# A change to a kernel

A Trainium2 kernel in Tile. Each change is traced through the code before it is run; then its result is given, and at the end why.

## The inputs

From the reference program:

~~~python
kernel_name = 'mk_decoder_postln_d1_seqx_r8_bf5c67'
~~~

The reference program's inputs, by name, type and shape:

~~~text
x: float32 [8, 256, 128]
ctx_1024: float32 [8, 256, 128]
L0_attn_ln_g: float32 [128]
L0_attn_ln_b: float32 [128]
L0_attn_W_up1: float32 [256, 128]
L0_attn_conv_w: float32 [256, 1, 4]
L0_attn_conv_b: float32 [256]
L0_attn_W_ll: float32 [288, 256]
L0_attn_b_ll: float32 [288]
L0_attn_A_log: float32 [256, 16]
L0_attn_W_up2: float32 [256, 128]
L0_attn_W_down: float32 [128, 256]
L0_attn_b_down: float32 [128]
L0_xattn_ln_l_w: float32 [128]
L0_xattn_ln_l_b: float32 [128]
L0_xattn_ln_c_w: float32 [128]
L0_xattn_ln_c_b: float32 [128]
L0_xattn_Wq: float32 [128, 1024]
L0_xattn_Wkv: float32 [128, 2048]
L0_xattn_Wo: float32 [1024, 128]
L0_xattn_bo: float32 [128]
L0_ffn_Wqkv: float32 [6, 128, 3072]
L0_ffn_q_scale: float32 [6, 64]
L0_ffn_k_scale: float32 [6, 64]
L0_ffn_Wo: float32 [6, 1024, 128]
L0_ffn_ln_g: float32 [6, 128]
L0_ffn_ln_b: float32 [6, 128]
L0_ffn_W1: float32 [6, 128, 682]
L0_ffn_b1: float32 [6, 682]
L0_ffn_W2: float32 [6, 341, 128]
L0_ffn_b2: float32 [6, 128]
~~~

## The kernel

This version passes the check below. Parts that the changes do not touch are left out, as marked.

~~~python
from contextlib import ExitStack
import numpy as np
import concourse.bass as bass
import concourse.tile as tile
from concourse import mybir
from concourse._compat import with_exitstack
FP = mybir.dt.float32
AF = mybir.ActivationFunctionType
ALU = mybir.AluOpType
AX = mybir.AxisListType
P = 128
B, S, D = 8, 256, 128
NPAIR = B // 2
TP = 2 * S
EPS = 1e-5
DI, NS, KC = 256, 16, 4
H, HD = 16, 64
INNER = H * HD
NHB = INNER // P
CLIP = 11.0
DEPTH = 6
W = 32
NW = S // W
QK_SCALE = 8.0
DFF = int(D * 4 * 2 / 3)
FB = [(0, 128), (128, 128), (256, DFF - 256)]
NEG = -1.0e30
_COLS = [
# ... lines 29 to 32 left out
_OFF, NCOL = {}, 0
# ... lines 34 to 37 left out
def decoder_kernel(ctx: ExitStack, tc: tile.TileContext, a: dict, out: bass.AP):
    nc = tc.nc
    V, A, G, T = nc.vector, nc.scalar, nc.gpsimd, nc.tensor
    keep = ctx.enter_context(tc.tile_pool(name="keep", bufs=1))
    xp = ctx.enter_context(tc.tile_pool(name="xp", bufs=2))
    lnp = ctx.enter_context(tc.tile_pool(name="lnp", bufs=2))
    banks = []
    def psum(name, waits="pool"):
        return tc.tile_pool(name=name, bufs=2, space=bass.MemoryType.PSUM, reuse_waits=waits)
    def ps_big(name):
        return banks[-1].tile([P, 1024], FP, tag="big", name=name)
    def ps_s(name):
        return banks[-1].tile([P, 512], FP, tag="s", name=name)
    def ps_o(name):
        return banks[-1].tile([P, 512], FP, tag="o", name=name)
    def ps_two(name):
        return banks[-1].tile([P, 2, 512], FP, tag="two", name=name, bufs=1)
    t_in0 = keep.tile([P, 4, D], FP, name="t_in0")
    nc.sync.dma_start(out=t_in0, in_=a["x"][0:2].rearrange("b (c q) d -> q (b c) d", q=P))
    ident = keep.tile([P, P], FP, name="ident")
    nc.scalar.dma_start(out=ident, in_=a["c_ident"])
    cols = keep.tile([P, NCOL], FP, name="cols")
    nc.scalar.dma_start(out=cols, in_=a["cols"])
    mean_w = keep.tile([P, P], FP, name="mean_w")
    G.memset(mean_w, 1.0 / D)
    eps_t = keep.tile([P, 1], FP, name="eps_t")
    G.memset(eps_t, EPS)
    tiny = keep.tile([P, 2], FP, name="tiny")
    for i, v in enumerate((-1e-24, 1e-24)):
        G.memset(tiny[:, i : i + 1], v)
    def col(name, i=0, n=P):
        o = _OFF[name] + i
        return cols[:n, o : o + 1]
    table = []
    def with_table(f, *args, **kw):
        with tc.issue_after(table[-1].ins) if table else ExitStack():
            return f(*args, **kw)
    logs = []
    def load_table(name="natural_log_exp_and_others"):
        late = name == "exp_and_others" and logs
        with tc.issue_after(logs[-1].ins) if late else ExitStack():
            table.append(tc.keep_in_program_order(A.preload_act_table_set(name)))
    def inv_root(dst, src, bias=0.0):
        logs.append(with_table(A.activation, dst, src, AF.Ln, bias=bias))
        return with_table(A.activation, dst, dst, AF.Exp, scale=-0.5)
    def layernorm_steps(x, dst, g=None, b=None, view=lambda t: t, fine=False, wide=True):
        n = x.shape[1]
        mu = ps_s("ln_mu")[:, :n]
        T.matmul(mu, lhsT=mean_w, rhs=x, start=True, stop=True)
        if fine:
            yield
        xc = lnp.tile([P, TP], FP, name="ln_xc")[:, :n]
        V.tensor_tensor(xc, x, mu, ALU.subtract)
        sq = lnp.tile([P, TP], FP, name="ln_sq")[:, :n]
# ... lines 92 to 103 left out
        else:
# ... lines 105 to 110 left out
            rs = lnp.tile([P, 4], FP, name="ln_rs")
# ... lines 112 to 124 left out
    def layernorm(*args):
        for _ in layernorm_steps(*args):
            pass
    def turned_tokens(t):
        tp = ps_s("t_ps")
        for j in range(4):
            T.transpose(tp[:, j * P : (j + 1) * P], t[:, j, :], ident)
        return tp
    def layernorm_tokens(t, on_act=False):
        st = lnp.tile([P, 4, 6], FP, name="bn_st")
        mv = lnp.tile([P, 4, 2], FP, name="bn_mv")
# ... lines 136 to 138 left out
        rs = lnp.tile([P, 4], FP, name="ln_rs")
# ... lines 140 to 151 left out
    def one_by_one(*gens):
        for g in gens:
            yield from g
    def new_x(p):
        return xp.tile([P, TP], FP, tag=f"x{p}", name=f"x{p}")
    x1 = [None] * NPAIR
    early2 = ctx.enter_context(ExitStack())
    w2p = early2.enter_context(tc.tile_pool(name="s2w", bufs=1))
    right2 = ctx.enter_context(ExitStack())
    pools2 = [right2.enter_context(tc.tile_pool(name="s2a", bufs=1, side="right"))]
    w2, first = {}, {}
    def load2():
        for name, src in (("wq", a["L0_xattn_Wq"]), ("wkv", a["L0_xattn_Wkv"])):
            w2[name] = w2p.tile([P, src.shape[1]], FP, name=name)
            nc.sync.dma_start(out=w2[name], in_=src)
        w2["wo"] = w2p.tile([P, NHB, D], FP, name="wo2")
        nc.sync.dma_start(
            out=w2["wo"], in_=a["L0_xattn_Wo"].rearrange("(k p) e -> p k e", p=P)
        )
# ... lines 171 to 181 left out
        def leave():
            dst, o, scale = out.pop(0)
            A.activation(dst, o, AF.Copy, scale=scale)
        for i, (dst, w, src, scale) in enumerate(work):
# ... lines 186 to 197 left out
    def project(p, got):
        wq, wkv = w2["wq"], w2["wkv"]
        sp = pools2[0]
        t_in = sp.tile([P, 4, D], FP, name="t_in")
# ... lines 202 to 208 left out
        cn = sp.tile([P, TP], FP, name="cn")
        A.activation(cn, turned_tokens(t_in), AF.Identity, bias=col("ctx_b"), scale=col("ctx_w"))
        yield
        la = sp.tile([P, TP], FP, name="la")
# ... lines 213 to 215 left out
        sp = pools2[p % 2]
        qT = sp.tile([P, NHB, TP], FP, name="qT2", bufs=1)
        kT = sp.tile([P, NHB, TP], FP, name="kT2", bufs=1)
        v = sp.tile([P, 4, INNER], FP, name="v2", bufs=1)
# ... lines 220 to 248 left out
    with (
        psum("ps1") as ps1, tc.tile_pool(name="s1w", bufs=1) as wp,
        tc.tile_pool(name="s1", bufs=2) as sp, tc.tile_pool(name="s1d", bufs=2, space=bass.MemoryType.DRAM) as dp,
    ):
        banks.append(ps1)
        load_table()
        def load_x(p):
            t_in = sp.tile([P, 4, D], FP, name="t_in", bufs=1)
            nc.sync.dma_start(
                out=t_in, in_=a["x"][2 * p : 2 * p + 2].rearrange("b (c q) d -> q (b c) d", q=P)
            )
            return t_in
        w_up1 = wp.tile([P, DI], FP, name="w_up1")
        nc.sync.dma_start(out=w_up1, in_=a["w_up1T"])
        w_ll = wp.tile([P, 2, DI + 2 * NS], FP, name="w_ll")
        nc.sync.dma_start(out=w_ll, in_=a["w_llT"].rearrange("(k p) e -> p k e", p=P))
        w_up2 = wp.tile([P, DI], FP, name="w_up2")
        nc.sync.dma_start(out=w_up2, in_=a["w_up2T"])
        w_dn = wp.tile([P, 2, D], FP, name="w_dn")
        nc.sync.dma_start(out=w_dn, in_=a["w_downT"].rearrange("(k p) e -> p k e", p=P))
        aa = wp.tile([P, 2 * NS], FP, name="aa")
        ia = wp.tile([P, 2 * NS], FP, name="ia")
        iaT = wp.tile([NS, 2, P], FP, name="iaT")
        def decay():
            with_table(A.activation, aa, cols[:, _OFF["a_log"] : _OFF["a_log"] + 2 * NS], AF.Exp)
            V.tensor_scalar(aa, aa, -1.0, None, ALU.mult)
            V.reciprocal(ia, aa)
        def turn_decay():
            i_ps = ps_s("i_ps")
            for h in range(2):
                T.transpose(i_ps[:NS, h * P : (h + 1) * P], ia[:, h * NS : (h + 1) * NS], ident)
            A.copy(iaT.rearrange("n h p -> n (h p)"), i_ps[:NS, : 2 * P])
        w_tap = wp.tile([P, 2, KC, P], FP, name="w_tap")
# ... lines 282 to 295 left out
        half_b = wp.tile([P, 2], FP, name="half_b")
        V.tensor_scalar(half_b, cols[:, _OFF["conv_b"] : _OFF["conv_b"] + 2], 0.5, None, ALU.mult)
        V.tensor_scalar(w_up2, w_up2, 0.5, None, ALU.mult)
        twice = wp.tile([P, P], FP, name="twice")
        V.tensor_scalar(twice, ident, 2.0, None, ALU.mult)
        xns = [wp.tile([P, 2, KC - 1 + S], FP, name=f"xn{i}") for i in range(2)]
        for t in xns:
            G.memset(t[:, :, 0 : KC - 1], 0.0)
        wzs = [wp.tile([P, 2, 1 + S], FP, name=f"wz{i}") for i in range(4)]
        for t in wzs:
            G.memset(t[:, :, 0:1], 0.0)
        def two(t):
            return t.rearrange("p (b s) -> p b s", b=2)
        exps = []
        def behind_exps():
            return tc.issue_after(exps[-1].ins) if exps else ExitStack()
        def pre(p, got, t_in=None):
# ... lines 313 to 337 left out
            for h in range(2):
                m = sp.tile([P, TP], FP, tag=f"xm{h}", name="xm")
# ... lines 340 to 351 left out
            bc_sb = sp.tile([2 * NS, TP], FP, name="bc", bufs=1)
            with behind_exps():
                A.activation(bc_sb, bc_ps[: 2 * NS], AF.Identity, bias=col("b_bc", 0, 2 * NS))
            bc = dp.tile([2 * NS, TP], FP, name="bc_dram")
            nc.scalar.dma_start(out=bc, in_=bc_sb)
            cb = sp.tile([NS, TP], FP, name="cb", bufs=1)
            got.update(bc=bc, bc_sb=bc_sb, cb=cb, b_ps=[])
            def step_of(h):
                d_ps = ps_s("d_ps")
                for k in range(2):
                    T.matmul(
                        d_ps, lhsT=w_ll[:, k, h * P : (h + 1) * P], rhs=xm[k],
                        start=(k == 0), stop=(k == 1),
                    )
                return d_ps
            def softplus(h, d_ps):
                e = sp.tile([P, TP], FP, name="ez")
                with behind_exps():
                    A.activation(e, d_ps, AF.Abs, bias=col("b_dt", h))
                z = sp.tile([P, TP], FP, name="z", bufs=1)
# ... lines 372 to 377 left out
                t = sp.tile([P, TP], FP, tag=f"dt{h}", name="dt")
                (G if p else V).tensor_tensor(t, z, e, ALU.add)
                dt.append(t)
            for h in range(2):
                d_ps = step_of(h)
                t = ps1.tile([P, TP], FP, tag="ab", name="b_ps")
# ... lines 384 to 390 left out
        def post(p, x, gate, y):
            pool, *tags = (sp, "yg0", "yg1", "r") if p < NPAIR - 1 else (pools2[0], "cn", "la", "ct")
            yg = []
            for h in range(2):
                t = pool.tile([P, TP], FP, tag=tags[h], name="yg")
# ... lines 396 to 403 left out
            r = pool.tile([P, TP], FP, tag=tags[2], name="r", bufs=1)
# ... lines 405 to 407 left out
        def minus_bc(c):
            c_ps = ps_s("c_ps")
            T.matmul(
                c_ps[:NS], lhsT=ident[: 2 * NS, NS : 2 * NS], rhs=c["bc_sb"], start=True, stop=True
            )
            return c_ps
        def stored_bc(c, c_ps):
            V.scalar_tensor_tensor(c["cb"], c_ps[:NS], -1.0, c["bc_sb"][:NS], ALU.mult, ALU.mult)
        def gate_products(p, c):
            c["g_ps"] = []
            for h in range(2):
                c["g_ps"].append(ps_s("g_ps"))
                T.matmul(
                    c["g_ps"][h], lhsT=w_up2[:, h * P : (h + 1) * P],
                    rhs=xns[p % 2][:, :, KC - 1 :], start=True, stop=True,
                )
        def gate_tanhs(c):
            for h in range(2):
                g = sp.tile([P, TP], FP, tag=f"gate{h}", name="gate")
                with_table(A.activation, g, c["g_ps"][h], AF.Tanh)
                c["gate"].append(g)
        def gates(c):
            for g, g_ps in zip(c["gate"], c["g_ps"]):
                V.scalar_tensor_tensor(g, g, 1.0, g_ps, ALU.add, ALU.mult)
        def prepare(p, c, n):
# ... lines 433 to 437 left out
            elif n == 4:
                A.copy(c["x"], c["tp"])
                st = lnp.tile([P, 4, 6], FP, name="bn_st")
                mv = c["mv"] = lnp.tile([P, 4, 2], FP, name="bn_mv")
# ... lines 442 to 444 left out
            elif n == 5:
                t, mv = c["t_in"], c["mv"]
                rs = lnp.tile([P, 4], FP, name="ln_rs")
                inv_root(rs, mv[:, :, 1], eps_t)
                V.scalar_tensor_tensor(mv[:, :, 0], mv[:, :, 0], -1.0, rs, ALU.mult, ALU.mult)
                for j in range(4):
                    A.activation(
                        t[:, j, :], t[:, j, :], AF.Identity, bias=mv[:, j, 0:1],
                        scale=rs[:, j : j + 1],
                    )
                c["tp"] = turned_tokens(t)
            elif n == 6:
                xn = xns[p % 2][:, :, KC - 1 :]
                A.activation(xn, two(c["tp"]), AF.Identity, bias=col("ssm_b"), scale=col("ssm_g"))
                c["acc"] = [ps_s("conv") for h in range(2)]
                for h in range(2):
# ... lines 461 to 465 left out
            elif n in (7, 8, 9):
                if n > 7:
                    m, h = c["xm"][n - 8], n - 8
                    V.scalar_tensor_tensor(m, c["acc"][h], half_b[:, h : h + 1], m, ALU.add, ALU.mult)
                if n == 7:
                    load_table("exp_and_others")
                if n < 9:
                    h = n - 7
                    m = sp.tile([P, TP], FP, tag=f"xm{h}", name="xm")
                    with_table(A.activation, m, c["acc"][h], AF.Tanh, bias=half_b[:, h : h + 1])
                    A.activation(m, m, AF.Identity, bias=1.0)
                    c["xm"].append(m)
                else:
                    c["bc_ps"] = ps_s("bc_ps")
                    for k in range(2):
                        T.matmul(
                            c["bc_ps"][: 2 * NS], lhsT=w_ll[:, k, DI:], rhs=c["xm"][k],
                            start=(k == 0), stop=(k == 1),
                        )
            elif n == 10:
                bc_sb = c["bc_sb"] = sp.tile([2 * NS, TP], FP, name="bc", bufs=1)
                A.activation(
                    bc_sb, c["bc_ps"][: 2 * NS], AF.Identity, bias=col("b_bc", 0, 2 * NS)
                )
                c["bc"] = dp.tile([2 * NS, TP], FP, name="bc_dram")
                nc.scalar.dma_start(out=c["bc"], in_=bc_sb)
                gate_products(p, c)
            elif n == 11:
                gate_tanhs(c)
            elif n == 12:
                gates(c)
                load_table()
                c["cb"] = sp.tile([NS, TP], FP, name="cb", bufs=1)
                c["c_ps"] = minus_bc(c)
                c["d_ps"] = dt_product(c, 0)
            elif n == 13:
                stored_bc(c, c["c_ps"])
                c["ze"] = softplus(0, c["d_ps"])
                c["d_ps"] = dt_product(c, 1)
            elif n == 14:
                dt_sum(c, 0)
                c["ze"] = softplus(1, c["d_ps"])
            elif n == 15:
                dt_sum(c, 1)
        def dt_product(c, h):
            d_ps = ps_s("d_ps")
            for k in range(2):
                T.matmul(
                    d_ps, lhsT=w_ll[:, k, h * P : (h + 1) * P], rhs=c["xm"][k],
                    start=(k == 0), stop=(k == 1),
                )
            return d_ps
        def softplus(h, d_ps):
            e = sp.tile([P, TP], FP, name="ez")
            A.activation(e, d_ps, AF.Abs, bias=col("b_dt", h))
            z = sp.tile([P, TP], FP, name="z", bufs=1)
            A.activation(z, d_ps, AF.Relu, bias=col("b_dt", h))
            with_table(A.activation, e, e, AF.Exp, scale=-1.0)
            logs.append(with_table(A.activation, e, e, AF.Ln, bias=1.0))
            return z, e
        def dt_sum(c, h):
            t = sp.tile([P, TP], FP, tag=f"dt{h}", name="dt")
            G.tensor_tensor(t, *c["ze"], ALU.add)
            c["dt"].append(t)
        def ended(p, c, n):
            if n == 1:
                yg = []
                for h in range(2):
                    t = sp.tile([P, TP], FP, tag=f"yg{h}", name="yg")
                    V.tensor_tensor(t, c["y"][h], c["gate"][h], ALU.mult)
                    yg.append(t)
                d_ps = c["dn"] = ps_s("dn_ps")
                for h in range(2):
                    T.matmul(d_ps, lhsT=w_dn[:, h, :], rhs=yg[h], start=(h == 0), stop=False)
                T.matmul(d_ps, lhsT=twice, rhs=c["x"], start=False, stop=True)
            elif n == 2:
                c["r"] = sp.tile([P, TP], FP, tag="r", name="r", bufs=1)
                A.activation(c["r"], c["dn"], AF.Identity, bias=col("ssm_bd"))
                start_y(pairs[p + 1])
                c["ln"] = ps_s("ln_mu")
                T.matmul(c["ln"], lhsT=mean_w, rhs=c["r"], start=True, stop=True)
            elif n == 3:
                c["xc"] = lnp.tile([P, TP], FP, name="ln_xc")
                V.tensor_tensor(c["xc"], c["r"], c["ln"], ALU.subtract)
                sq = lnp.tile([P, TP], FP, name="ln_sq")
                A.activation(sq, c["xc"], AF.Square)
                c["ln"] = ps_s("ln_var")
                for j in range(4):
                    T.matmul(
                        c["ln"][:, j : j + 1], lhsT=sq[:, j * P : (j + 1) * P], rhs=mean_w[:, 0:1],
                        start=True, stop=True,
                    )
            elif n == 4:
                rs = lnp.tile([P, 4], FP, name="ln_rs")
                inv_root(rs, c["ln"][:, 0:4], eps_t)
                c["ln"] = ps_s("ln_bc")
                for j in range(4):
                    T.matmul(
                        c["ln"][:, j * P : (j + 1) * P],
                        lhsT=rs[:, j : j + 1].to_broadcast([P, P]), rhs=ident,
                        start=True, stop=True,
                    )
            elif n == 5:
                x1[p] = new_x(p)
                V.tensor_tensor(x1[p], c["xc"], c["ln"], ALU.mult)
        waiting, late = [], []
        def add_up():
            while late and "y" in late[0][0]:
                c, h, n, mc = late.pop(0)
                T.matmul(c["y"][h], lhsT=ident, rhs=mc, start=False, stop=(n == NS - 1))
        def decay_of(i):
            if "ab" not in i:
                i["ab"] = ps1.tile([P, TP], FP, tag="ab", name="ab")
                o = i["h"] * NS + i["n"]
                with_table(
                    A.activation, i["ab"], i["c"]["dt"][i["h"]], AF.Exp, scale=aa[:, o : o + 1]
                )
        def scan_next():
            i = waiting.pop(0)
            decay_of(i)
            m = sp.tile([P, TP], FP, name="m")
            for b in range(2):
                t = slice(b * S, (b + 1) * S)
                V.tensor_tensor_scan(m[:, t], i["dw"][:, t], i["ab"][:, t], 0.0, ALU.add, ALU.mult)
            mc = sp.tile([P, TP], FP, name="mc", bufs=6)
            G.tensor_tensor(mc, m, i["rows"][:, 1, :], ALU.mult)
            late.append((i["c"], i["h"], i["n"], mc))
        def start_y(c):
            y = [ps_o("y0"), ps_o("y1")]
            for h in range(2):
                s_ps = ps_s("s_ps")
                T.matmul(s_ps, lhsT=iaT[:, h, :], rhs=c["cb"], start=True, stop=True)
                t = sp.tile([P, TP], FP, tag=f"yg{h}", name="xs1")
                V.tensor_tensor(t, c["xm"][h], s_ps, ALU.mult)
                T.matmul(y[h], lhsT=ident, rhs=t, start=True, stop=False)
            c["y"] = y
        def state(p, c, n):
            add_up()
            rows = sp.tile([P, 2, TP], FP, name="rows", bufs=4)
            early = n < len(c["b_ps"])
            for i in range(1 if early else 0, 2):
                r = i * NS + n
                nc.sync.dma_start(
                    out=rows[:, i, :], in_=c["bc"][r : r + 1, :].to_broadcast([P, TP])
                )
            for h in range(2):
                o = h * NS + n
                w = wzs.pop(0)
                wzs.append(w)
                V.scalar_tensor_tensor(
                    w[:, :, 1:], two((c["xm"] if n < 2 else c["xp1"])[h]), ia[:, o : o + 1],
                    two(c["b_ps"][n] if early else rows[:, 0, :]), ALU.mult, ALU.mult,
                )
                dw = sp.tile([P, TP], FP, name="dw", bufs=3)
                G.tensor_tensor(two(dw), w[:, :, 1:], w[:, :, :S], ALU.subtract)
                waiting.append(dict(c=c, h=h, n=n, dw=dw, rows=rows))
                if len(waiting) > 2:
                    scan_next()
                if p or n > 1:
                    for i in waiting:
                        decay_of(i)
        pairs = [{} for _ in range(NPAIR)]
        last = pre(0, pairs[0], t_in0)
        engines = {
            mybir.EngineType.PE, mybir.EngineType.Activation, mybir.EngineType.DVE,
            mybir.EngineType.Pool,
        }
        with tc.manual_schedule(engines=engines):
            for _ in range(3):
                next(last)
            taps()
            for _ in range(3):
                next(last)
            decay()
            for _ in range(2):
                next(last)
        order1 = ExitStack()
        order1.enter_context(tc.manual_schedule(engines=engines))
        for p in range(NPAIR):
            c = pairs[p]
            if p == 1:
                load2()
            for n in range(NS):
                state(p, c, n)
                if n == 0:
                    c["xp1"] = []
                    for h in range(2):
                        t = ps1.tile([P, TP], FP, tag=f"xm{h}", name="xm_ps", bufs=1)
                        A.copy(t, c["xm"][h])
                        c["xp1"].append(t)
                if p == 0:
                    if n == 1:
                        stored_bc(c, minus_bc(c))
                        turn_decay()
                        start_y(c)
                        gate_products(0, c)
                    elif n == 2:
                        load_table("exp_and_others")
                        gate_tanhs(c)
                    elif n == 3:
                        gates(c)
                        load_table()
                if p:
                    ended(p - 1, pairs[p - 1], n)
                if p < NPAIR - 1:
                    prepare(p + 1, pairs[p + 1], n)
                else:
                    if n == 0:
                        beside = project(0, first)
                    if n == 1 or n > 2:
                        next(beside, None)
        while waiting:
            scan_next()
        add_up()
        for _ in beside:
            pass
        order1.close()
        last = post(NPAIR - 1, *(pairs[-1][i] for i in ("x", "gate", "y")))
        next(last)
    x2 = [None] * NPAIR
    pools3, fixed3, x3, done = {}, {}, [], set()
    wts, thirds, tabs = {}, {}, {}
    ff = iter(())
    def load_third(d, c):
        w = pools3["w"].tile([P, INNER], FP, name="wqkv", bufs=4)
        nc.sync.dma_start(out=w, in_=a["L0_ffn_Wqkv"][d][:, c * INNER : (c + 1) * INNER])
        thirds[d, c] = w
    def load_table3(d):
        sc = pools3["w"].tile([P, 2, HD], FP, name="sc", bufs=1)
        for i, src in enumerate((a["L0_ffn_q_scale"], a["L0_ffn_k_scale"])):
            nc.sync.dma_start(out=sc[:, i, :], in_=src[d : d + 1, :].to_broadcast([P, HD]))
        tab = pools3["w"].tile([P, 4, 2, HD], FP, name="tab")
        for i in range(2):
            G.tensor_tensor(
                tab[:, 2 * i], fixed3["rot"][:, 2 * i],
                sc[:, i].unsqueeze(1).to_broadcast([P, 2, HD]), ALU.mult,
            )
            for u in range(2):
                o, f = slice(u * 32, u * 32 + 32), slice(32 - u * 32, 64 - u * 32)
                G.tensor_tensor(
                    tab[:, 2 * i + 1, :, f], fixed3["rot"][:, 2 * i + 1, :, o],
                    sc[:, i, f].unsqueeze(1).to_broadcast([P, 2, 32]), ALU.mult,
                )
        tabs[d] = tab
    def load(d):
        wo = pools3["w"].tile([P, NHB, D], FP, name="wo3")
# ... lines 712 to 718 left out
        w1 = pools3["w"].tile([P, 2 * DFF], FP, name="w1")
        nc.sync.dma_start(out=w1, in_=a["L0_ffn_W1"][d])
        w2 = pools3["w"].tile([P, 3, D], FP, name="w2")
# ... lines 722 to 726 left out
    def batch(xs, b):
        return xs[b // 2][:, (b % 2) * S : (b % 2 + 1) * S]
    seq = [(d, b) for d in range(DEPTH) for b in range(B)]
    tiles3 = [(wh, g) for wh in range(2) for g in range(2)]
    got = [{} for _ in seq]
    def shift(n):
        d, b = seq[n]
        if d + 1 < DEPTH:
            if b == 3:
                load(d + 1)
                load_table3(d + 1)
            if b == 6:
                load_third(d + 1, 0)
        x = batch(x2 if d == 0 else x3, b)
        xs = pools3["a"].tile([P, S], FP, name="xs", bufs=3)
        G.memset(xs[HD:, 0:1], 0.0)
        A.copy(xs[:HD, :], x[:HD, :])
        A.copy(xs[HD:, 1:], x[HD:, : S - 1])
        got[n]["xs"] = xs
        got[n]["ss"] = pools3["a"].tile([P, 4, H], FP, name="ss", bufs=3)
        got[n]["rn"] = pools3["a"].tile([P, 4, H], FP, name="rn", bufs=3)
    def proj(n, c, tb, name):
        pr = ps_big(name)
        for i in range(2):
            T.matmul(
                pr[:, i * 512 : (i + 1) * 512], lhsT=got[n]["xs"][:, tb * P : (tb + 1) * P],
                rhs=thirds[seq[n][0], c][:, i * 512 : (i + 1) * 512], start=True, stop=True,
            )
        return pr
    def query_key(n, c, tb):
        d, b = seq[n]
        pr = proj(n, c, tb, "qk_ps")
        p3 = pr.rearrange("p (h d) -> p h d", h=H)
        t = pools3["a"].tile([P, H, HD], FP, name="qk", bufs=4)
        rb = pools3["a"].tile([P, H, HD], FP, name="rb", bufs=1)
# ... lines 762 to 764 left out
        )
        V.tensor_tensor(t, p3, cs, ALU.mult)
        V.tensor_tensor(rb, p3, sn, ALU.mult)
        for u in range(2):
            o, f = slice(u * 32, u * 32 + 32), slice(32 - u * 32, 64 - u * 32)
            G.tensor_tensor(t[:, :, o], t[:, :, o], rb[:, :, f], ALU.add)
        sq = pools3["a"].tile([P, H, HD], FP, name="sq", bufs=1)
        A.activation(sq, p3, AF.Square)
        got[n][c, tb] = t
        got[n]["sq"] = sq
        if tb == 1 and b == B - 1 and d + 1 < DEPTH:
            load_third(d + 1, c + 1)
    def squares(n, c, tb):
        V.tensor_reduce(got[n]["ss"][:, 2 * c + tb, :], got[n]["sq"], AX.X, ALU.add)
    def root(n, c, tb):
        ss, rn = (got[n][x][:, 2 * c + tb, :] for x in ("ss", "rn"))
        with tc.issue_after(copied[-1].ins) if copied else ExitStack():
            with_table(A.activation, ss, ss, AF.Relu, bias=tiny[:, 0:1])
        rooted.append(inv_root(rn, ss, tiny[:, 1:2]))
    def value(n, tb):
        t = pools3["b"].tile([P, INNER], FP, name="v3", bufs=4)
        A.copy(t, proj(n, 2, tb, "v_ps"))
        got[n]["v", tb] = t
    def normalise(n, c, tb):
        t = got[n][c, tb]
        r = got[n]["rn"][:, 2 * c + tb, :].unsqueeze(2).to_broadcast([P, H, HD])
        G.tensor_tensor(t, t, r, ALU.mult)
    def turn(n, c, tb):
# ... lines 793 to 800 left out
        if c == 0:
            q = pools3["b"].tile([P, NHB, P], FP, name="qT3", bufs=3)
# ... lines 803 to 825 left out
    def scores(n, wh):
        qT, kz = got[n]["qT", wh], fixed3["kz"]
        s_ps = ps_two("s3_ps")
        for g in range(2):
            for j in range(4):
                k0 = (4 * wh + j) * W
                for i in range(4):
                    for e in range(2):
# ... lines 834 to 840 left out
                        )
        got[n]["s_ps"] = s_ps
    def masked(n, t):
        wh, g = tiles3[t]
        shape = [P, 4, 2, 2 * W]
        pw = pools3["b"].tile(shape, FP, name="pw", bufs=5)
        V.tensor_tensor(
            pw,
            got[n]["s_ps"][:, :, g * 256 : (g + 1) * 256].rearrange("p e (w k) -> p w e k", w=4),
            fixed3["mask"][:, 4 * wh : 4 * wh + 4, :].unsqueeze(2).to_broadcast(shape), ALU.add,
        )
        got[n]["pw", t] = pw, pools3["b"].tile([P, 2, 4, 2], FP, name="mx", bufs=5)
    def peak(n, t):
        pw, mx = got[n]["pw", t]
        V.tensor_reduce(mx[:, 0], pw, AX.X, ALU.max)
        G.tensor_tensor(pw, pw, mx[:, 0].unsqueeze(3).to_broadcast([P, 4, 2, 2 * W]), ALU.subtract)
    def place(n, t):
        got[n]["vz", t] = spread([got[n].get(("v", tb)) for tb in range(2)], *tiles3[t])
    def weigh(n, t):
        pw, mx = got[n]["pw", t]
        with_table(A.activation, pw, pw, AF.Exp)
    def add_weights(n, t):
        pw, mx = got[n]["pw", t]
        V.tensor_reduce(mx[:, 1], pw, AX.X, ALU.add)
        V.reciprocal(mx[:, 1], mx[:, 1])
        G.tensor_tensor(pw, pw, mx[:, 1].unsqueeze(3).to_broadcast([P, 4, 2, 2 * W]), ALU.mult)
    def turn_weights(n, t):
        pw, mx = got[n]["pw", t]
        t_ps = ps_s("pT_ps")
        for j in range(4):
            T.transpose(
                t_ps[:, j * P : (j + 1) * P], pw[:, j].rearrange("p e k -> p (e k)"), ident
            )
        pT = pools3["b"].tile([P, 4, P], FP, name="pT", bufs=4)
        turned.append(A.copy(pT.rearrange("p j q -> p (j q)"), t_ps))
        got[n]["pT", t] = pT
    def attend(n, wh):
        o_ps = ps_two("o3_ps")
        for g in range(2):
            pT, vz = got[n]["pT", 2 * wh + g], got[n]["vz", 2 * wh + g]
            for j in range(4):
                for i in range(4):
                    for e in range(2):
                        r = slice(e * HD, (e + 1) * HD)
                        c = (4 * g + j) * HD
                        T.matmul(
                            o_ps[i * W : (i + 1) * W, e, c : c + HD],
                            lhsT=pT[r, j, i * W : (i + 1) * W], rhs=vz[r, j, i, :],
                            start=True, stop=True, tile_position=(e * HD, i * W),
                        )
        oT = got[n]["oT", wh] = pools3["b"].tile([P, 2, 2, 4 * HD], FP, name="oT3")
        for g in range(2):
            V.transpose(oT[:, g], o_ps[:, :, g * 256 : (g + 1) * 256])
    def project_out(n, wh):
        d, b = seq[n]
        y_ps = ps_s("y3_ps")
        for hb in range(NHB):
            T.matmul(
                y_ps[:, :P], lhsT=wts[d][0][:, hb, :],
                rhs=got[n]["oT", wh][:, hb // 4, (hb // 2) % 2, :].rearrange(
                    "p (w h q) -> p h w q", w=4, h=2
                )[:, hb % 2],
                start=(hb == 0), stop=(hb == NHB - 1),
            )
        half = slice(wh * P, (wh + 1) * P)
        V.tensor_tensor(
            batch(x3, b)[:, half], batch(x2 if d == 0 else x3, b)[:, half], y_ps[:, :P],
            ALU.add,
        )
        if wh:
            got[n].clear()
    def feed_forward(d, p, b=None):
        w1, w2 = wts[d][1:3]
        at = slice(0, TP) if b is None else slice(b * S, (b + 1) * S)
        m = at.stop - at.start
        x = x3[p][:, at]
        if b == 0:
            t0, t1 = (pools3["w"].tile([P, INNER], FP, tag="wqkv", name="fw", bufs=4) for _ in range(2))
            xs, hh = t0[:, :m], t0[:, m : 4 * m]
            xn, gts = t1[:, :m], [t1[:, (1 + j) * m : (2 + j) * m] for j in range(3)]
        else:
            xs = pools3["b"].tile([P, TP], FP, name="fxs", bufs=1)[:, :m]
            xn = pools3["b"].tile([P, TP], FP, name="fxn", bufs=1)[:, :m]
            hh, gts = None, []
        parts = [slice(i, i + S) for i in range(0, m, S)]
        def late(i):
            G.memset(xs[HD:, i : i + 1], 0.0)
            A.copy(xs[:HD, i : i + S], x[:HD, i : i + S])
            A.copy(xs[HD:, i + 1 : i + S], x[HD:, i : i + S - 1])
        for c in parts:
            late(c.start)
            if len(parts) > 1 and not c.start:
                yield
        if len(parts) == 1:
            yield
        xc = lnp.tile([P, TP], FP, name="ln_xc")[:, :m]
        sq = lnp.tile([P, TP], FP, name="ln_sq")[:, :m]
        for c in parts:
            mu = ps_s("ln_mu")[:, :S]
            T.matmul(mu, lhsT=mean_w, rhs=xs[:, c], start=True, stop=True)
            V.tensor_tensor(xc[:, c], xs[:, c], mu, ALU.subtract)
            A.activation(sq[:, c], xc[:, c], AF.Square)
            yield
        var = ps_s("ln_var")[:, :m]
        T.matmul(var, lhsT=mean_w, rhs=sq, start=True, stop=True)
        inv_root(sq, var, eps_t)
        V.scalar_tensor_tensor(xn, xc, col("ff_g", d), sq, ALU.mult, ALU.mult)
        A.activation(xn, xn, AF.Identity, bias=col("ff_b", d))
        yield
        if b != 0:
            hh = pools3["b"].tile([P, 3 * TP], FP, name="fh", bufs=1)[:, : 3 * m]
        hh = hh.rearrange("p (j t) -> p j t", j=3)
        def up(i, blocks):
            if blocks[0] < 2:
                pr = ps_big("f_ps")
            for j in blocks:
                f0, n = FB[j]
                o = (pr[:, j * TP : j * TP + m] if j < 2 else ps_s("f_ps")[:, :m])[:n]
                T.matmul(
                    o, lhsT=w1[:, i * DFF + f0 : i * DFF + f0 + n], rhs=xn, start=True, stop=True
                )
                yield j, n, o
        def product(j, n, o):
            V.scalar_tensor_tensor(
                hh[:n, j, :], o, col("ff_b1", d * 6 + j, n), gts[j][:n], ALU.add, ALU.mult
            )
        gates = list(up(1, (0, 1, 2)))
        yield
        for j, n, o in gates:
            if b != 0:
                gts.append(pools3["b"].tile([P, TP], FP, name="fg", bufs=3)[:, :m])
            with tc.issue_after(turned[-1].ins), tc.issue_after(rooted[-1].ins):
                A.activation(gts[j][:n], o, AF.Gelu, bias=col("ff_b1", d * 6 + 3 + j, n))
        load_table()
        if b != 0:
# ... lines 976 to 980 left out
        for c in parts:
            y_ps = ps_s("f2_ps")[:, :S]
            for j, (f0, n) in enumerate(FB):
                T.matmul(y_ps, lhsT=w2[:n, j, :], rhs=hh[:n, j, c], start=(j == 0), stop=(j == 2))
            V.scalar_tensor_tensor(x[:, c], y_ps, col("ff_b2", d), x[:, c], ALU.add, ALU.add)
            yield
    def finish(p, b=None):
        at = slice(0, TP) if b is None else slice(b * S, (b + 1) * S)
        x = x3[p][:, at]
        m = at.stop - at.start
        V.tensor_tensor(x, x, x2[p][:, at], ALU.add)
        yield from layernorm_steps(x, x)
        yield
        tp = ps_s("st_ps")[:, :m]
        for j in range(m // P):
            T.transpose(tp[:, j * P : (j + 1) * P], x[:, j * P : (j + 1) * P], ident)
        ot = pools3["w"].tile([P, INNER], FP, tag="wqkv", name="st_o", bufs=4)[:, :m]
        A.copy(ot, tp)
        o = out[2 * p : 2 * p + 2] if b is None else out[2 * p + b : 2 * p + b + 1]
        nc.sync.dma_start(
            out=o.rearrange("b (c q) d -> q (b c) d", q=P),
            in_=ot.rearrange("q (c d) -> q c d", d=D),
        )
        yield
    q, k = 0, 1
    slots = [
        (weigh, 0, 1), (place, 0, 1), (value, 1, 0), (scores, 0, 1),
        ("end", 0), (masked, 0, 2), (masked, 0, 3), (squares, 1, k, 0), (turn, 1, q, 0),
        (peak, 0, 2), ("end", 1), ("ff",), (turn_weights, 0, 0), (add_weights, 0, 1),
        (query_key, 1, k, 1), (root, 1, k, 0), (normalise, 1, k, 0),
        ("end", 1), (weigh, 0, 2), (place, 0, 2), (project_out, -1, 0),
        (attend, -1, 1), (squares, 1, k, 1), (turn, 1, k, 0),
        (peak, 0, 3), ("end", 0), ("ff",), (turn_weights, 0, 1), (add_weights, 0, 2),
        (query_key, 2, q, 0), (root, 1, k, 1), (normalise, 1, k, 1), (shift, 3),
        (weigh, 0, 3), (place, 0, 3), (value, 1, 1), (scores, 1, 0),
        ("end", 0), (masked, 1, 0), (masked, 1, 1), (squares, 2, q, 0), (turn, 1, q, 1),
        (peak, 1, 0), ("end", 1), ("ff",), (turn_weights, 0, 2), (add_weights, 0, 3),
        (root, 2, q, 0), ("late",), (query_key, 2, q, 1), (normalise, 2, q, 0),
        (weigh, 1, 0), (place, 1, 0), (project_out, -1, 1),
        (attend, 0, 0), (squares, 2, q, 1), (turn, 1, k, 1),
        (peak, 1, 1), ("end", 0), ("end", 1), ("ff",), (turn_weights, 0, 3), (add_weights, 1, 0),
        (query_key, 2, k, 0), (root, 2, q, 1), (normalise, 2, q, 1),
    ]
    queue, turned, rooted, copied = [], [], [], []
    def ends():
        while True:
            while queue and next(queue[0], queue) is queue:
                queue.pop(0)
            yield
    end = ends()
    def run(n):
        nonlocal ff
        for f, *args in slots:
            k, *args = args or [0]
            if f == "ff" or (f == "late" and n % 2):
                next(ff, None)
            elif f == "late":
                pass
            elif f == "end":
                if k != n % 2:
                    next(end)
            elif 0 <= n + k < len(seq) and (f, n + k, *args) not in done:
                f(n + k, *args)
                if f is project_out and args[0]:
                    d, b = seq[n + k]
                    last = d == DEPTH - 1
                    if b % 2:
                        ff = feed_forward(d, b // 2)
                        next(ff)
                    elif last and b == B - 2:
                        queue.extend((feed_forward(d, b // 2, 0), finish(b // 2, 0)))
                    if last and b % 2 and b > 1:
                        queue.append(finish(b // 2 - 1))
    def begin():
        for name in ("w", "a"):
            pools3[name] = ctx.enter_context(
                tc.tile_pool(name=f"s3{name}", bufs=2, side="right", reuse_waits="tile")
            )
        fixed3["rot"] = pools3["w"].tile([P, 4, 2, HD], FP, name="rot", bufs=1)
        nc.sync.dma_start(out=fixed3["rot"], in_=a["c_rot"])
        for c in range(3):
            load_third(0, c)
        load_table3(0)
        load(0)
        yield
        steps = [(shift, 0)]
        for c in range(2):
            for tb in range(2):
                steps += [
                    (f, 0, c, tb) for f in (query_key, squares, root, normalise)
                ]
        for f, *args in steps:
            f(*args)
            done.add((f, *args))
            yield
    banks.append(ctx.enter_context(psum("ps", "tile")))
    with tc.tile_pool(name="s2", bufs=2, reuse_waits="tile") as sp:
        pools2.append(sp)
        ones = sp.tile([P, HD], FP, name="ones", bufs=1)
        G.memset(ones, 1.0)
        def weights(qT, kT, b, hb):
            s_ps = ps_big("s2_ps")
            for kb in range(2):
                k0 = b * S + kb * P
                for e in range(2):
                    r = slice(e * HD, (e + 1) * HD)
                    o = e * TP + kb * S
                    T.matmul(
                        s_ps[:, o : o + S], lhsT=kT[r, hb, k0 : k0 + P],
                        rhs=qT[r, hb, b * S : (b + 1) * S], start=True, stop=True,
                    )
            w = sp.tile([P, 2, 2, S], FP, name="w2", bufs=3)
            wf = w.rearrange("p e k q -> p (e k q)")
            V.tensor_scalar(wf, s_ps, CLIP, -CLIP, ALU.min, ALU.max)
            with_table(A.activation, wf, wf, AF.Exp)
            ws = sp.tile([P, 2, S], FP, name="ws2")
            G.tensor_tensor(ws, w[:, :, 0, :], w[:, :, 1, :], ALU.add)
            return w, ws
        def values(v, oT, b, hb, w, ws):
# ... lines 1100 to 1108 left out
            for e in range(2):
                T.matmul(
                    o_ps[e * HD : (e + 1) * HD, S:], lhsT=ones, rhs=ws[:, e, :],
                    start=True, stop=True, tile_position=(0, e * HD),
                )
            den = sp.tile([P, S], FP, name="den2")
            with_table(A.activation, den, o_ps[:, S:], AF.Ln)
            with_table(A.activation, den, den, AF.Exp, scale=-1.0)
            V.tensor_tensor(oT[:, hb, b * S : (b + 1) * S], o_ps[:, :S], den, ALU.mult)
        o2_ps = ps_two("o2_ps")
        load_table()
        todo = [(b, hb) for b in range(2) for hb in range(NHB)]
        nxt = first
        for p in range(NPAIR):
            cur, nxt = nxt, {}
            if p == NPAIR - 1:
                right2.close()
            ahead = project(p + 1, nxt) if p + 1 < NPAIR else begin()
            if p == 0:
                ahead = one_by_one(last, ahead)
            oT = sp.tile([P, NHB, TP], FP, name="oT2", bufs=1)
            ws = []
            for i in range(len(todo) + 2):
                if i < len(todo):
                    ws.append(weights(cur["qT"], cur["kT"], *todo[i]))
                if i >= 2:
                    values(cur["v"], oT, *todo[i - 2], *ws[i - 2])
                next(ahead, None)
            for _ in ahead:
                pass
            y_ps = ps_s("y2_ps")
            for hb in range(NHB):
# ... lines 1141 to 1143 left out
            r = new_x(p)
            V.scalar_tensor_tensor(r, y_ps, col("bo"), x1[p], ALU.add, ALU.add)
            x2[p] = new_x(p)
            if p < NPAIR - 1:
                layernorm(r, x2[p])
            else:
                ff = layernorm_steps(r, x2[p])
    early2.close()
    with ExitStack() as st:
        cp = st.enter_context(tc.tile_pool(name="s3c", bufs=1, reuse_waits="tile"))
        pools3["b"] = st.enter_context(tc.tile_pool(name="s3", bufs=2, reuse_waits="tile"))
        fixed3["mask"] = cp.tile([P, NW, 2 * W], FP, name="mask")
        nc.sync.dma_start(out=fixed3["mask"], in_=a["c_mask"])
        fixed3["kz"] = cp.tile([P, NHB, W + S], FP, name="kz")
        fixed3["vzs"] = [cp.tile([P, 4, 4, HD], FP, name=f"vz{i}") for i in range(6)]
        for t in [fixed3["kz"]] + fixed3["vzs"]:
            G.memset(t, 0.0)
        x3.extend(new_x(p) for p in range(NPAIR))
        with tc.manual_schedule(engines={mybir.EngineType.PE, mybir.EngineType.DVE}):
            shift(1)
            for n in range(-1, len(seq)):
                run(n)
            project_out(len(seq) - 1, 0)
            attend(len(seq) - 1, 1)
            for _ in ff:
                pass
            next(end)
            project_out(len(seq) - 1, 1)
            tail = feed_forward(DEPTH - 1, NPAIR - 1, 1)
            queue.append(finish(NPAIR - 2))
            while queue:
                next(tail, None)
                next(end)
            for _ in tail:
                pass
            for _ in finish(NPAIR - 1, 1):
                pass
def _constants():
    f = np.float32
    t = np.arange(S, dtype=f)
    half = np.arange(0, HD, 2, dtype=f)
    inv_freq = (f(1.0) / f(10000.0) ** (half / f(HD))).astype(f)
    freqs = t[:, None] * inv_freq[None, :]
    freqs = np.concatenate([freqs, freqs], -1)
    base = ((half + f(0.4 * HD)) / f(1.4 * HD)).astype(f)
    power = (t - S // 2) / f(W // 2)
    scale = base[None, :] ** power[:, None]
    scale = np.concatenate([scale, scale], -1)
    cos, sin = np.cos(freqs), np.sin(freqs)
    sin = np.concatenate([-sin[:, : HD // 2], sin[:, HD // 2 :]], -1)
    rot = np.stack(
        [cos * scale * f(QK_SCALE), sin * scale * f(QK_SCALE), cos / scale, sin / scale]
    ).astype(f)
    rot = rot.reshape(4, 2, P, HD).transpose(2, 0, 1, 3)
    i, w, j = np.arange(W)[:, None, None], np.arange(NW)[None, :, None], np.arange(2 * W)
    seen = (i <= j) & (j <= i + W) & ((w > 0) | (j >= W))
    mask = np.where(seen, f(0.0), f(NEG)).astype(f)
    return {
        "c_ident": np.eye(P, dtype=f),
        "c_rot": np.ascontiguousarray(rot),
        "c_mask": np.ascontiguousarray(np.tile(mask, (4, 1, 1))),
    }
def _columns(i):
    def halves(v):
        return v.reshape(2, P, -1).transpose(1, 0, 2).reshape(P, -1)
    def pad(v):
        return np.pad(v, [(0, P - v.shape[0]), (0, 0)])
    b1 = [
        pad(np.asarray(i["L0_ffn_b1"])[d, u * DFF + f0 : u * DFF + f0 + n, None])
        for d in range(DEPTH) for u in range(2) for f0, n in FB
    ]
    parts = {
        "ssm_g": i["L0_attn_ln_g"][:, None], "ssm_b": i["L0_attn_ln_b"][:, None],
        "ssm_bd": i["L0_attn_b_down"][:, None],
        "lat_w": i["L0_xattn_ln_l_w"][:, None], "lat_b": i["L0_xattn_ln_l_b"][:, None],
        "ctx_w": i["L0_xattn_ln_c_w"][:, None], "ctx_b": i["L0_xattn_ln_c_b"][:, None],
        "bo": i["L0_xattn_bo"][:, None],
        "conv_w": halves(i["L0_attn_conv_w"].reshape(DI, KC)),
        "conv_b": halves(i["L0_attn_conv_b"]), "b_dt": halves(i["L0_attn_b_ll"][:DI]),
        "b_bc": pad(i["L0_attn_b_ll"][DI:, None]), "a_log": halves(i["L0_attn_A_log"]),
        "ff_g": i["L0_ffn_ln_g"].T, "ff_b": i["L0_ffn_ln_b"].T, "ff_b2": i["L0_ffn_b2"].T,
        "ff_b1": np.concatenate(b1, 1),
    }
    return np.ascontiguousarray(np.concatenate([parts[n] for n, _ in _COLS], 1))
_AS_IS = [
# ... lines 1229 to 1231 left out
_TRANSPOSED = {
# ... lines 1233 to 1235 left out
def kernel(**inputs):
# ... lines 1237 to 1242 left out
    arrays["cols"] = _columns(inputs)
    nc = _bacc.Bacc("TRN2", target_bir_lowering=False, num_devices=1)
    aps = {
        k: nc.dram_tensor(f"in_{k}", v.shape, FP, kind="ExternalInput").ap()
        for k, v in arrays.items()
    }
    out = nc.dram_tensor("out_0", (B, S, D), FP, kind="ExternalOutput").ap()
    with tile.TileContext(nc) as tc:
        decoder_kernel(tc, aps, out)
    r = _run(nc, [{f"in_{k}": v for k, v in arrays.items()}], core_ids=[0])
    return r.results[0]["out_0"]
~~~

## The check

Each version is built for the chip and then run in the instruction-level simulator with its race detector on. The run must end, and the outputs must be finite and agree with the reference within bounds. A version can fail by a data race, a semaphore race, a deadlock, NaN or inf, wrong values, a read of memory that it has not written, or a refusal by the build. The simulator fills memory that was never written with NaN and refuses most reads of bytes that still belong to an earlier tile. Tile gives a tile its slot at its first write; tiles of one tag take their slots in the order in which the code first writes them, while other ready work may be reordered; a deadlock over slots is found when the kernel is built.

## Change 1, to the kernel above

~~~diff
--- before.py
+++ after.py
@@ -541,7 +541,7 @@
             elif n == 2:
                 c["r"] = sp.tile([P, TP], FP, tag="r", name="r", bufs=1)
                 A.activation(c["r"], c["dn"], AF.Identity, bias=col("ssm_bd"))
-                start_y(pairs[p + 1])
+                pairs[p + 1]["y"] = [ps_o("y0"), ps_o("y1")]
                 c["ln"] = ps_s("ln_mu")
                 T.matmul(c["ln"], lhsT=mean_w, rhs=c["r"], start=True, stop=True)
             elif n == 3:
@@ -568,11 +568,13 @@
             elif n == 5:
                 x1[p] = new_x(p)
                 V.tensor_tensor(x1[p], c["xc"], c["ln"], ALU.mult)
+            elif n in (7, 8):
+                skip_y(pairs[p + 1], n - 7)
         waiting, late = [], []
         def add_up():
             while late and "y" in late[0][0]:
                 c, h, n, mc = late.pop(0)
-                T.matmul(c["y"][h], lhsT=ident, rhs=mc, start=False, stop=(n == NS - 1))
+                T.matmul(c["y"][h], lhsT=ident, rhs=mc, start=(n == 0), stop=(n == NS - 1))
         def decay_of(i):
             if "ab" not in i:
                 i["ab"] = ps1.tile([P, TP], FP, tag="ab", name="ab")
@@ -590,15 +592,12 @@
             mc = sp.tile([P, TP], FP, name="mc", bufs=6)
             G.tensor_tensor(mc, m, i["rows"][:, 1, :], ALU.mult)
             late.append((i["c"], i["h"], i["n"], mc))
-        def start_y(c):
-            y = [ps_o("y0"), ps_o("y1")]
-            for h in range(2):
-                s_ps = ps_s("s_ps")
-                T.matmul(s_ps, lhsT=iaT[:, h, :], rhs=c["cb"], start=True, stop=True)
-                t = sp.tile([P, TP], FP, tag=f"yg{h}", name="xs1")
-                V.tensor_tensor(t, c["xm"][h], s_ps, ALU.mult)
-                T.matmul(y[h], lhsT=ident, rhs=t, start=True, stop=False)
-            c["y"] = y
+        def skip_y(c, h):
+            s_ps = ps_s("s_ps")
+            T.matmul(s_ps, lhsT=iaT[:, h, :], rhs=c["cb"], start=True, stop=True)
+            t = sp.tile([P, TP], FP, tag=f"yg{h}", name="xs1")
+            V.tensor_tensor(t, c["xm"][h], s_ps, ALU.mult)
+            T.matmul(c["y"][h], lhsT=ident, rhs=t, start=False, stop=False)
         def state(p, c, n):
             add_up()
             rows = sp.tile([P, 2, TP], FP, name="rows", bufs=4)
@@ -657,7 +656,7 @@
                     if n == 1:
                         stored_bc(c, minus_bc(c))
                         turn_decay()
-                        start_y(c)
+                        c["y"] = [ps_o("y0"), ps_o("y1")]
                         gate_products(0, c)
                     elif n == 2:
                         load_table("exp_and_others")
@@ -665,6 +664,8 @@
                     elif n == 3:
                         gates(c)
                         load_table()
+                    elif n in (4, 5):
+                        skip_y(c, n - 4)
                 if p:
                     ended(p - 1, pairs[p - 1], n)
                 if p < NPAIR - 1:
~~~

### Trace

1. Hunks in order.
   - `ended`, n == 2: `start_y(pairs[p + 1])` becomes a bare allocation of two `ps_o` tiles (tag "o").
   - `ended`, n in (7, 8): new call `skip_y(pairs[p + 1], n - 7)`.
   - `add_up`: `start=(n == 0)` replaces `start=False` on the `y[h]` matmul.
   - `start_y` is replaced by `skip_y(c, h)`: one "s" PSUM tile, one `yg{h}` SBUF tile, one DVE multiply, and two matmuls, the second into `c["y"][h]` with start=False.
   - Pair 0, n == 1: only the two `ps_o` tiles are made.
   - Pair 0, n in (4, 5): `skip_y(c, n - 4)`.

2. Is the first matmul into each y tile the one with start=True?
   - Pair 0: state 0 appends two items to `waiting`. State 1 pushes it past 2 twice, so `late` receives (n 0, h 0) and (n 0, h 1).
   - `c["y"]` is set after state 1. State 2 begins with `add_up()`, which issues both n = 0 products with start=True. The skip matmuls follow at n = 4 and 5.
   - Pair 1: state(1, 0) scans pair 0's n = 15 items, and state(1, 1) drains them before scanning pair 1's n = 0 items. At state(1, 2), `"y" in late[0][0]` is false, so they stay queued.
   - `ended` n = 2 sets y. State(1, 3) drains (0, 0), (0, 1), (1, 0), (1, 1), the first two with start=True.
   - y0 and y1 each fill their own 2 KiB bank, so one start clears only its own sum. The Trainium skill's page on PSUM says the clearing covers the bank holding the output, and that a matmul without the flag adds where the bit is set. The start order is right.

3. Does the late start change `mc` occupancy (bufs=6)? Four entries wait when state(1, 3) drains them. The old code had the same four, since its `start_y` also ran in `ended` n == 2. Six slots suffice.

4. Is the previous pair's y finished before the "o" slots are written again? `V.tensor_tensor(t, c["y"][h], c["gate"][h], ALU.mult)` runs in `ended` n == 1. The new y is first written in state 3, after it on PE, and Tile supplies the slot wait. Nothing else uses tag "o" here in the printed lines.

5. Are the operands of `skip_y` still live at their later place?
   - `cb` has bufs=1. Its next tile is made in `prepare` n == 12 and written at 13, after the reads at 7 and 8 (4 and 5 for pair 0).
   - `xm{h}` lives in `sp` with two slots. At n = 7 and 8 of pair p, `prepare(p + 1)` takes the other slot.
   - `iaT` is written by `turn_decay()` at pair 0, n = 1, before n = 4.
   - `yg{h}` has two slots. The `ended` n == 1 product is read by the `w_dn` matmul long before n = 7.
   All are written under the names that are read. The matmul shapes and the single PSUM input of the DVE multiply match the old `start_y`.

6. Where do the "s" slots stand when `skip_y` asks for one? Tag "s" in `ps1` has bufs=2 and `ps_s` passes no override. The other printed tags are o (2), ab (2), xm0 and xm1 (1 each), which with s make 8 banks, so there are exactly two s slots.

7. Pair 0, n = 4 and 5.
   - At n = 1 the s tiles are `c_ps`, `i_ps`, `g_ps`, `g_ps`. `gates(c)` at n = 3 is the last DVE reader of both `g_ps`.
   - `prepare(1, ..., 3)` is left out. A `c["tp"]` is read at n == 4 by `A.copy(c["x"], c["tp"])`, so at most that tile is visibly live.
   - The s tile at n = 4 can take the other slot. At n = 5 the next follows a `tp` already read on ACT. No cycle appears in printed lines.

8. Pair 1, n = 6: call order is `state(1, 6)`, `ended(0, ..., 6)` (nothing), `prepare(2, ..., 6)`. The last runs `c["acc"] = [ps_s("conv") for h in range(2)]`. The body of its `for h` loop is left out, but no branch after it fills `acc`, and n = 7 onward only reads it. Thus both s slots belong to `acc[0]` and `acc[1]`.

9. When are those two released?
   - `acc[0]`: tanh on ACT at `prepare` n = 7, then `V.scalar_tensor_tensor(m, c["acc"][h], ...)` in the `if n > 7` branch at n = 8, h = 0.
   - `acc[1]`: tanh at n = 8, then the same DVE line at n = 9, h = 1.
   So the earliest slot comes free after a DVE instruction of `prepare(2, ..., 8)`.

10. Pair 1, n = 7: `ended(0, ..., 7)` precedes `prepare(2, ..., 7)` and calls `skip_y(pairs[1], 0)`. Its `s_ps` matmul is the first write of a third s tile. Can it obtain a slot?
   - PE: `T.matmul(s_ps, ...)` needs the release of `acc[0]`, hence the DVE line of `prepare` n = 8.
   - DVE: `V.tensor_tensor(t, c["xm"][h], s_ps, ALU.mult)` in the same `skip_y` needs that matmul's result, and stands in the code before the n = 8 line.

11. Could DVE run the n = 8 line first? `order1.enter_context(tc.manual_schedule(engines=engines))` surrounds the whole loop, and `engines` lists PE, Activation, DVE and Pool, so these queues keep the written order. Tiles of one tag are also first written in code order, so `s_ps` cannot move in front of `acc`. PE waits for DVE's n = 8 instruction, and DVE sits at its n = 7 instruction waiting for PE. The cycle is closed.

12. Did the old code avoid this by its placement? Its two `s_ps` tiles were taken in `ended` n == 2, and `acc` came at n = 6. Between there and the release of `acc[0]`, no printed line takes an s tile. `bc_ps`, at n = 9, comes after both DVE readers. The shift to n = 7 and 8 puts a request inside the window in which both slots are held.

13. Other pairs: p = 2 meets the same cycle with `prepare(3)`. At p = 3 there is no `prepare`, so `acc` does not hold the slots, and the cycle is absent there.

14. Weighing: the accumulation start, operand lifetimes and `mc` depth hold. The slot cycle at pair 1, n = 7 depends on no timing, and slot deadlocks are found when the kernel is built, ahead of any value check. The forecast is a deadlock over the two "s" slots.

Verdict before the run: it deadlocks (chance of passing: 4 in 100).

### Result

The version deadlocked.

~~~text
DeadlockException: Deadlock detected!
Tile t_in_2508 (needed by I-2509, InstDMACopy from kernel.py::202) is waiting for a slot of tag 't_in' (without tag= or offset=, a tile's tag is its name) of pool 's2a' (bufs=1); all of that tag's slots are held by t_in_1897.
Tile rows_1136 (needed by I-1137, InstDMACopy from kernel.py::607) is waiting for a slot of tag 'rows' (without tag= or offset=, a tile's tag is its name) of pool 's1' (bufs=4); all of that tag's slots are held by rows_1006, rows_1040, rows_1074, rows_1103.
Tile ab_1051 (needed by I-1052, InstActivation from kernel.py::74) is waiting for a slot of tag 'ab' (without tag= or offset=, a tile's tag is its name) of pool 'ps1' (bufs=2); all of that tag's slots are held by ab_1017, ab_1027.
Tile s_ps_1029 (needed by I-1030, InstMatmult from kernel.py::597) is waiting for a slot of tag 's' of pool 'ps1' (bufs=2); all of that tag's slots are held by conv_994, conv_995.
If the tiles on a line above must be live at the same time, raise bufs= for their tag or give some of them another tag.
  line 1251, in kernel: with tile.TileContext(nc) as tc:
~~~

## Trying a fix

Steps 8 to 11 found this fault. In the message, s_ps_1029 (matmul I-1030, kernel.py::597) lacks an "s" slot of ps1, bufs=2; conv_994 and conv_995 hold both. The waits on ab_1051, rows_1136 and t_in_2508 likely follow from it. The skip must run before conv takes both slots.

~~~diff
--- before.py
+++ after.py
@@ -569,6 +569,6 @@
                 x1[p] = new_x(p)
                 V.tensor_tensor(x1[p], c["xc"], c["ln"], ALU.mult)
-            elif n in (7, 8):
-                skip_y(pairs[p + 1], n - 7)
+            if n in (5, 6):
+                skip_y(pairs[p + 1], n - 5)
         waiting, late = [], []
         def add_up():
~~~

At n = 5 the skip follows the last reader of ln_bc, and at n = 6 it precedes conv. One s slot can hold the turned tokens while the other serves s_ps, whose DVE reader follows directly. The sum still starts in state 3, and cb and xm stay live. The plain if lets n = 5 run both parts. The main risk is pair 3, where left-out steps of project may hold s tiles; a pass is likely. Chance of passing: 87 in 100.

The patched version passed the check.

The run confirms the two-slot cause and the patch for all pairs, pair 3 with its left-out `project` steps included; it was not run on a chip. The patch cures the fault for the check. It gives up only the later place at trips 7 and 8; the two halves stay on separate trips. "The skip must run before conv takes both slots" is too strict: a trip after `acc` is released, such as n = 10, looks open too.

## Why change 1 failed

The rule that decides the case comes from the code: tag "s" has two slots, and `manual_schedule(engines=engines)` holds PE and DVE to the written order. A request for a third tile is therefore safe only if the instruction that frees a slot does not stand behind the requester's own reader. Before the change, `start_y` took its tiles in `ended` n == 2, several trips before `acc` took both slots, and that order protected these lines.

On a chip. The build stops while the instructions are being ordered, so no program exists and nothing reaches a chip.

The trace in hindsight. The forecast was right, and steps 8 to 11 decided it. Step 7 rested partly on left-out `prepare` lines; the message shows no wait there, and the pass of the patched version, which leaves pair 0's calls at n = 4 and 5, settles that doubt. Step 13's forecast of the same cycle at p = 2 was not run on its own, since the build stopped first; the patched version moves the call for that pair too.

To carry over. When a change moves a call that takes a PSUM slot to a later trip of a manually ordered schedule, list which tiles hold that tag's slots at the new place. Then check that the instruction releasing one of them does not stand later on an engine that the moved call itself blocks.
